# A change to a kernel

A Trainium2 kernel in raw Bass. Each change is traced through the code before it is run; then its result is given, and at the end why.

## The inputs

From the reference program:

~~~python
kernel_name = 'mk_vit_tower_cls_d4_tok_img256_r4_ffa447'
~~~

The reference program's inputs, by name, type and shape:

~~~text
x: float32 [2, 64, 128, 64]
cls_tok: float32 [1, 1, 64]
L0_tok_W: float32 [64, 1152]
L0_attn_x_mix: float32 [6, 64]
L0_attn_W_r: float32 [64, 64]
L0_attn_W_k: float32 [64, 64]
L0_attn_W_v: float32 [64, 64]
L0_attn_W_o: float32 [64, 64]
L0_attn_A_w: float32 [64, 64]
L0_attn_B_w: float32 [64, 64]
L0_attn_b_w: float32 [64]
L0_attn_A_a: float32 [64, 64]
L0_attn_B_a: float32 [64, 64]
L0_attn_b_a: float32 [64]
L0_attn_A_g: float32 [64, 128]
L0_attn_B_g: float32 [128, 64]
L0_attn_k_k: float32 [64]
L0_attn_k_a: float32 [64]
L0_attn_r_k: float32 [64]
L0_attn_gn_w: float32 [64]
L0_attn_gn_b: float32 [64]
L0_ffn_attention_mask: float32 [8, 1, 1, 1024]
L0_ffn_wr: float32 [64, 1]
L0_ffn_br: float32 [1]
L0_ffn_w1: float32 [64, 256]
L0_ffn_b1: float32 [256]
L0_ffn_w2: float32 [256, 64]
L0_ffn_b2: float32 [64]
L1_attn_Wq: float32 [64, 64]
L1_attn_bq: float32 [64]
L1_attn_Wk: float32 [64, 64]
L1_attn_bk: float32 [64]
L1_attn_Wv: float32 [64, 64]
L1_attn_bv: float32 [64]
L1_ffn_ln1_w: float32 [64]
L1_ffn_ln2_w: float32 [64]
L1_ffn_wq: float32 [64, 64]
L1_ffn_wk: float32 [32, 64]
L1_ffn_wv: float32 [32, 64]
L1_ffn_wo: float32 [64, 64]
L1_ffn_router_w: float32 [8, 64]
L1_ffn_w1: float32 [8, 170, 64]
L1_ffn_w2: float32 [8, 64, 170]
L1_ffn_w3: float32 [8, 170, 64]
L2_attn_w_qkv: float32 [192, 64]
L2_attn_w_proj: float32 [64, 64]
L2_attn_qn_w: float32 [2]
L2_attn_kn_w: float32 [2]
L2_ffn_router_w: float32 [32, 64]
L2_ffn_router_b: float32 [32]
L2_ffn_W1: float32 [32, 64, 16]
L2_ffn_b1: float32 [32, 16]
L2_ffn_W2: float32 [32, 16, 64]
L2_ffn_b2: float32 [32, 64]
L3_attn_wq: float32 [512, 65]
L3_attn_wv: float32 [512, 65]
L3_attn_wk: float32 [8, 64]
L3_attn_fanout_w: float32 [64, 65]
L3_attn_a2a: int32 [255]
L3_ffn_gate_w: float32 [64, 8]
L3_ffn_gate_b: float32 [8]
L3_ffn_w1: float32 [8, 64, 256]
L3_ffn_b1: float32 [8, 256]
L3_ffn_w2: float32 [8, 256, 64]
L3_ffn_b2: float32 [8, 64]
~~~

## The kernel

This version passes the check below. Parts that the changes do not touch are left out, as marked.

~~~python
from contextlib import ExitStack
import numpy as np
import concourse.bass as bass
from concourse import mybir
ALU = mybir.AluOpType
ACT = mybir.ActivationFunctionType
F32 = mybir.dt.float32
I32 = mybir.dt.int32
BF16 = mybir.dt.bfloat16
AX = mybir.AxisListType
B = 2
D = 64
SEQ = 1025
P = 114
NT = 9
T = B * NT
PADSEQ = P * NT
COLS = B * PADSEQ
GRP = 3 * P
NG = T // 3
LAST = P - 2
DECAY = -0.6065306597126334
MID = 56
# ... lines 24 to 27 left out
        self.eng, self.sem, self.n = eng, sem, 0
# ... lines 29 to 32 left out
def constants():
    c = {}
    ident = np.eye(128, dtype=np.float32)
    c["c_ident"] = ident
    c["c_ident2"] = np.concatenate([np.eye(64), np.eye(64)]).astype(np.float32)
# ... lines 38 to 41 left out
        for g in range(4):
            dft[g, slot, g] = (-np.sin(ang) if imag else np.cos(ang)) / 4.0
    dft = dft.reshape(72, 64)
    c["c_dft"] = dft.astype(np.float32)
    s = np.arange(P)[:, None]
# ... lines 47 to 54 stand in the diff
        lev.append(((s // (2 * l)) == (t // (2 * l))) & ((s // l) % 2 == 0) & ((t // l) % 2 == 1))
    halves = np.zeros((P, 8, 64), np.float32)
    for k, m in enumerate(lev[0:6] + [-lev[0].T.astype(np.float32), np.eye(P)]):
        halves[0:64, k] = m[0:64, 0:64]
        halves[64:P, k, 0:P - 64] = m[64:P, 64:P]
    c["c_halves"] = halves
    c["c_before"] = (t < s).astype(np.float32)
    rm = np.ones((P, 1), np.float32)
    rm[P - 1] = 0.0
    c["c_rowmask"] = rm
    fold = np.zeros((128, 240), np.float32)
# ... lines 66 to 100 left out
def bc(ap, n):
    return ap.unsqueeze(1).to_broadcast([ap.shape[0], n, ap.shape[1]])
# ... lines 103 to 107 left out
        self.ps = ctx.enter_context(nc.psum_tensor("ps", [128, 8, 512], F32))
        self.h = self.sb("h", [P, T, D])
        self.ident = self.sb("ident", [128, 128])
        self.written = nc.alloc_semaphore(name="out_written")
        self.sems = []
    def sb(self, name, shape, dt=F32, ctx=None):
        return (ctx or self.ctx).enter_context(self.nc.sbuf_tensor(name, shape, dt))
    def sem(self, name):
        self.sems.append(self.nc.alloc_semaphore(name=name))
        return self.sems[-1]
# ... lines 118 to 120 left out
            def _(pool):
                self.nc.clear_and_free_semaphores(self.sems)
# ... lines 123 to 125 left out
def transposes(nc, K, src, rows, cols, done, free=None):
# ... lines 127 to 135 left out
        ins = nc.tensor.transpose(K.ps[:, u // 3, (u % 3) * P:(u % 3 + 1) * P],
                                  x[:, 2 * u:2 * u + 2, :].rearrange("p a b -> p (a b)"), K.ident[0:P, 0:P])
        if u % 3 == 2:
            ins.then_inc(done, 1)
def layernorm_dve(nc, dve, link, x, out, tmp, st, var_ready, std_ready, eps=1e-5):
# ... lines 141 to 153 left out
def stage_embed(nc, K, A):
    with ExitStack() as ctx:
        sb = lambda n, s: K.sb("em_" + n, s, ctx=ctx)
        sem = lambda n: K.sem("em_" + n)
# ... lines 158 to 166 left out
        emb_ps, emb_sb, tr_ps, edge_ok = sem("emb_ps"), sem("emb_sb"), sem("tr_ps"), sem("edge_ok")
        h_ok = sem("h_ok")
        ps = K.ps
        x = A["x"]
        with nc.Block() as block:
            @block.sync
            def _(sp):
                W = A["L0_tok_W"].rearrange("(a g) (s c) -> g s a c", g=4, c=64)
# ... lines 175 to 181 left out
                sp.dma_start(K.ident[:], A["c_ident"]).then_inc(id_in, 16)
# ... lines 183 to 187 left out
            def _(act):
                for i in range(2):
                    act.wait_ge(wc_ps, i + 1)
                    nc.scalar.copy(Wc[:, :, 32 * i:32 * i + 32].rearrange("p l o -> p o l"),
                                   ps[:, 2 + i, :].rearrange("p (o l) -> p o l", l=16)).then_inc(wc_sb, 1)
                for g in range(NG):
                    act.wait_ge(tr_ps, g + 1)
                    nc.scalar.copy(K.h[:, 3 * g:3 * g + 3, :].rearrange("p a b -> p (a b)"),
                                   ps[0:P, g % 3, 0:192]).then_inc(h_ok, 1)
# ... lines 197 to 213 left out
            def _(pe):
# ... lines 215 to 220 left out
                def turn(g):
# ... lines 222 to 225 left out
                    ins.then_inc(tr_ps, 1)
                pe.wait_ge(wc_sb, 2)
                for b in range(2):
                    pe.wait_ge(x_in[b], 32)
                    pe.wait_ge(pad_ok, b + 1)
                    for l in range(16):
                        for half in range(2):
                            rows = slice(64 * half, 64 * half + 64)
# ... lines 234 to 248 left out
def stage_rwkv(nc, K, A):
    outer = ExitStack()
    with outer:
        sb = lambda n, s: K.sb("rw_" + n, s, ctx=outer)
        TM = sb("TM", [P, T, 384])
        pre = dict(rows=sb("rows", [P, 5, 64]), rel=sb("rel", [P, 2, P]), sums=sb("sums", [P, 2]),
                   mask4=sb("mask4", [P, 4, P]), half=sb("half", [P, 8, 64]),
                   scaled_in=K.sem("rw_scaled_in"), chunks_in=K.sem("rw_chunks_in"))
        rwkv_projections(nc, K, A, TM, pre)
        QT = sb("QT", [128, T, 3, P])
        BK = sb("BK", [P, T, 2, 64])
# ... lines 260 to 266 stand in the diff
        rwkv_output(nc, K, A, TM, O, bonus)
R_, K_, V_, G_, W_, A_ = (slice(64 * i, 64 * i + 64) for i in range(6))
def rwkv_projections(nc, K, A, TM, pre):
    with ExitStack() as ctx:
        sb = lambda n, s: K.sb("rp_" + n, s, ctx=ctx)
        sem = lambda n: K.sem("rp_" + n)
        ps, ident = K.ps, K.ident
        x2 = sb("x2", [P, T, 128])
        tmp = sb("tmp", [P, T, 64])
        st = sb("st", [P, 4, T])
        S = sb("S", [128, 2, PADSEQ + 1])
# ... lines 278 to 285 left out
        tr_ps, s_top, s_bot = sem("tr_ps"), sem("s_top"), sem("s_bottom")
# ... lines 287 to 290 left out
        with nc.Block() as block:
            @block.sync
            def _(sp):
                for half in range(2):
                    rows = slice(64 * half, 64 * half + 64)
                    for _, name, c, n in order:
                        sp.dma_start(WA[rows, c:c + n], A["L0_attn_" + name]).then_inc(w_in, 16)
                    with nc.allow_non_contiguous_dma(reason="six columns"):
                        sp.dma_start(mix[rows, :], A["L0_attn_x_mix"].rearrange("i d -> d i")).then_inc(mix_in, 16)
# ... lines 300 to 303 left out
                for i, n in enumerate(("b_w", "b_a", "k_k", "k_a", "r_k")):
                    sp.dma_start(pre["rows"][:, i, :], row(A["L0_attn_" + n], P)).then_inc(pre["scaled_in"], 16)
                sp.dma_start(pre["rel"][:], A["c_rel"]).then_inc(pre["scaled_in"], 16)
                sp.dma_start(pre["sums"][:], A["c_sums"]).then_inc(pre["scaled_in"], 16)
# ... lines 308 to 310 left out
            def _(pool):
                nc.gpsimd.memset(BB[:], 0.0).then_inc(z_ok, 1)
                pool.wait_ge(z_ok, 1)
                nc.gpsimd.memset(S[64:128, :, 0:1], 0.0).then_inc(z_ok, 1)
                pool.wait_ge(z_ok, 2)
                pool.wait_ge(x_ready, 1)
                nc.gpsimd.tensor_copy(x2[:, :, 64:128], x2[:, :, 0:64]).then_inc(x_twice, 1)
            @block.vector
            def _(dve):
# ... lines 320 to 328 left out
                for g in range(NG):
                    dve.wait_ge(tr_ps, g + 1)
# ... lines 331 to 336 left out
                for t in range(1, T, 2):
                    dve.wait_ge(tm_ps, t + 1)
                    nc.vector.tensor_copy(TM[:, t, :], ps[0:P, t % 8, 0:384]).then_inc(tm_dve, 1)
            @block.scalar
            def _(act):
                root_act(nc, act, st[:], var_ready, std_ready)
                for g in range(NG):
                    act.wait_ge(tr_ps, g + 1)
# ... lines 345 to 352 left out
                for t in range(0, T, 2):
                    act.wait_ge(tm_ps, t + 1)
                    nc.scalar.copy(TM[:, t, :], ps[0:P, t % 8, 0:384]).then_inc(tm_act, 1)
            @block.tensor
            def _(pe):
# ... lines 358 to 376 left out
                for t in range(T):
# ... lines 378 to 383 left out
                    c = slice(t * P, (t + 1) * P)
# ... lines 385 to 388 left out
def rwkv_scaled(nc, K, A, TM, QT, BK, Y, bonus, F, pre):
    with ExitStack() as ctx:
        sb = lambda n, s: K.sb("rs_" + n, s, ctx=ctx)
        sem = lambda n: K.sem("rs_" + n)
        ps, ident = K.ps, K.ident
        rows, rel, sums, c_in = pre["rows"], pre["rel"], pre["sums"], pre["scaled_in"]
        Bt, Kt = BK[:, :, 0], BK[:, :, 1]
        kk = sb("kk", [P, T, 64])
# ... lines 397 to 414 stand in the diff
            @block.vector
            def _(dve):
# ... lines 417 to 494 stand in the diff
        sb = lambda n, s: K.sb("rc_" + n, s, ctx=ctx)
        ps, ident = K.ps, K.ident
        sem = lambda n: K.sem("rc_" + n)
        M4 = sb("M4", [P, T, 4, P])
        XF = sb("XF", [P, T, P])
        mask4, half, c_in = pre["mask4"], pre["half"], pre["chunks_in"]
        sub, eye = half[:, 6], half[:, 7]
        flat = lambda a: a.rearrange("p a b -> p (a b)")
        LOW, HIGH, HB = slice(0, 64), slice(64, P), P - 64
        with ExitStack() as inner:
# ... lines 505 to 514 left out
            with nc.Block() as block:
# ... lines 516 to 575 left out
                def ident_add(dve, k):
# ... lines 577 to 580 left out
                    nc.vector.tensor_tensor(x, x, bc(eye, 12), ALU.add).then_inc(x0, 1)
# ... lines 582 to 610 left out
                def _(act):
                    for n in range(N):
                        act.wait_ge(t1_ps, n + 1)
                        if n >= GRPS:
                            act.wait_ge(dx_ps, n - GRPS + 1)
                        h = slice(0, P) if n < LAST else HIGH
                        nc.scalar.copy(flat(T1[h, n % GRPS]), ps[h, n % 4, 0:128]).then_inc(t1_sb, 1)
                @block.gpsimd
                def _(pool):
# ... lines 620 to 624 left out
                    for k in range(3):
# ... lines 626 to 631 left out
                        link(tt(NL[LOW, 0, s, :], M4[LOW, s, 0, LOW], bc(half[LOW, 1], 6), ALU.mult))
                        tt(NL[HIGH, 0, s, 0:HB], M4[HIGH, s, 0, HIGH], bc(half[HIGH, 1, 0:HB], 6),
                           ALU.mult).then_inc(nl_ok, 1)
                        pool.wait_ge(nl_ok, k + 1)
                    for lvl in range(1, len(LEVELS)):
                        if lvl >= 2:
                            pool.wait_ge(t1_ps, (lvl - 1) * GRPS)
                        link(tt(NL[LOW, lvl % 2], M4[LOW, :, 0, LOW], bc(half[LOW, lvl + 1], T), ALU.mult))
                        tt(NL[HIGH, lvl % 2, :, 0:HB], M4[HIGH, :, 0, HIGH], bc(half[HIGH, lvl + 1, 0:HB], T),
                           ALU.mult).then_inc(nl_ok, 1)
                        pool.wait_ge(nl_ok, lvl + 3)
                    pool.wait_ge(dx_ok, LAST)
# ... lines 644 to 654 stand in the diff
        with nc.Block() as block:
            @block.tensor
            def _(pe):
                for t in range(T):
                    ins = nc.tensor.matmul(ps[0:P, t // 6, (t % 6) * 64:(t % 6) * 64 + 64], M4[:, t, 2, :],
                                           TM[:, t, V_], start=True, stop=True)
                    if t % 6 == 5:
                        ins.then_inc(by_ps, 1)
                for g in range(NG):
                    pe.wait_ge(by_sb, g // 2 + 1)
                    if g >= 5:
                        pe.wait_ge(uz_sb, g - 4)
                    for t in range(3 * g, 3 * g + 3):
                        ins = nc.tensor.matmul(ps[0:P, 3 + g % 5, (t % 3) * 128:(t % 3) * 128 + 128], XF[:, t, :],
# ... lines 669 to 689 stand in the diff
                                lhs, rhs, start=(term == 0), stop=(term == (2 if c else 1)))
# ... lines 691 to 702 stand in the diff
                    for k in range(3):
                        ins = nc.tensor.transpose(ps[0:P, 5 + q, 128 * k:128 * k + 128], OF[:, q, k * P:(k + 1) * P],
                                                  ident[:])
                    ins.then_inc(ot_ps, 1)
            @block.scalar
            def _(act):
                for q in range(3):
                    act.wait_ge(by_ps, q + 1)
                    nc.scalar.copy(Y[:, 6 * q:6 * q + 6, 0:64],
                                   ps[0:P, q, 0:384].rearrange("p (a b) -> p a b", a=6)).then_inc(by_sb, 1)
# ... lines 713 to 718 stand in the diff
                for q in range(3):
                    act.wait_ge(ot_ps, q + 1)
# ... lines 721 to 741 stand in the diff
        sem = lambda n: K.sem("ro_" + n)
        ps = K.ps
        tmp = sb("tmp", [P, T, 64])
        on = sb("on", [P, T, 64])
# ... lines 746 to 750 left out
        c_in, chain, var_ready, std_ready = sem("c_in"), sem("chain"), sem("var"), sem("std")
        o_ok, tr_ps, tr_sb, y_ps = sem("o_ok"), sem("tr_ps"), sem("tr_sb"), sem("y_ps")
        with nc.Block() as block:
            @block.sync
            def _(sp):
                sp.dma_start(gn[:, 0, :], row(A["L0_attn_gn_w"], P)).then_inc(c_in, 16)
                sp.dma_start(gn[:, 1, :], row(A["L0_attn_gn_b"], P)).then_inc(c_in, 16)
                sp.wait_ge(z_ok, 1)
                for k in range(2):
                    sp.dma_start(Wo2[64 * k:64 * k + 64, 64 * k:64 * k + 64], A["L0_attn_W_o"]).then_inc(c_in, 16)
            @block.gpsimd
            def _(pool):
                nc.gpsimd.memset(Wo2[:], 0.0).then_inc(z_ok, 1)
            @block.vector
            def _(dve):
# ... lines 766 to 773 left out
                tt(on[:], on[:], TM[:, :, G_], ALU.mult).then_inc(o_ok, 1)
# ... lines 775 to 779 left out
            def _(act):
                root_act(nc, act, st[:], var_ready, std_ready)
                for q in range(3):
                    act.wait_ge(tr_ps, q + 1)
                    nc.scalar.copy(OT[:, q], ps[:, q, 0:GRP]).then_inc(tr_sb, 1)
            @block.tensor
            def _(pe):
                pe.wait_ge(o_ok, 1)
                pair_transposes(nc, K, on, tr_ps)
                pe.wait_ge(c_in, 64)
                for q in range(3):
                    pe.wait_ge(tr_sb, q + 1)
                    for k in range(3):
                        ins = nc.tensor.matmul(ps[0:P, 3 + q, 128 * k:128 * k + 128], OT[:, q, k * P:(k + 1) * P],
                                               Wo2[:], start=True, stop=True)
                    ins.then_inc(y_ps, 1)
def stage_depths(nc, K, A):
    KEEP = SEQ // 2 - 1
    with ExitStack() as ctx:
        sb = lambda n, s: K.sb("md_" + n, s, ctx=ctx)
        sem = lambda n: K.sem("md_" + n)
        ps = K.ps
        xn, tmp, st = sb("xn", [P, T, 64]), sb("tmp", [P, T, 64]), sb("st", [P, 4, T])
        wr = sb("wr", [P, 64])
        br = sb("br", [P, 1])
        before = sb("before", [P, P])
# ... lines 806 to 813 left out
        c_in, chain, var_ready, std_ready = sem("c_in"), sem("chain"), sem("var"), sem("std")
        x_ok, w_ok, tr_ps, tr_sb, row_ps, row_sb = (sem("x_ok"), sem("w_ok"), sem("tr_ps"), sem("tr_sb"),
                                                    sem("row_ps"), sem("row_sb"))
        hid_ps, hid_sb, y_ps, y_sb = sem("hid_ps"), sem("hid_sb"), sem("y_ps"), sem("y_sb")
        with nc.Block() as block:
            @block.sync
            def _(sp):
                sp.dma_start(wr[:], row(A["L0_ffn_wr"].rearrange("d o -> (d o)"), P)).then_inc(c_in, 16)
                sp.dma_start(br[:], row(A["L0_ffn_br"], P)).then_inc(c_in, 16)
                sp.dma_start(before[:], A["c_before"]).then_inc(c_in, 16)
                sp.dma_start(w1[:], A["L0_ffn_w1"]).then_inc(c_in, 16)
                sp.dma_start(w2[:], A["L0_ffn_w2"].rearrange("(k p) d -> p k d", p=128)).then_inc(c_in, 16)
                with nc.allow_non_contiguous_dma(reason="two columns"):
                    sp.dma_start(b1[:], A["L0_ffn_b1"].rearrange("(k p) -> p k", p=128)).then_inc(c_in, 16)
                sp.dma_start(b2[:], row(A["L0_ffn_b2"], 1)).then_inc(c_in, 16)
# ... lines 829 to 866 left out
            def _(act):
                root_act(nc, act, st[:], var_ready, std_ready)
                for g in range(NG):
                    act.wait_ge(tr_ps, g + 1)
                    nc.scalar.copy(XT[:, g * GRP:(g + 1) * GRP], ps[0:64, g, 0:GRP]).then_inc(tr_sb, 1)
# ... lines 872 to 880 left out
            def _(pe):
# ... lines 882 to 884 left out
                transposes(nc, K, lambda t: wc[:, t:t + 1].to_broadcast([P, P]), P, P, row_ps,
                           free=lambda g: pe.wait_ge(tr_sb, g + 1))
# ... lines 887 to 902 left out
def stage_linear(nc, K, A):
    H = 8
    with ExitStack() as ctx:
        sb = lambda n, s: K.sb("la_" + n, s, ctx=ctx)
        sem = lambda n: K.sem("la_" + n)
        ps = K.ps
        xn, tmp, st = sb("xn", [P, T, 64]), sb("tmp", [P, T, 64]), sb("st", [P, 4, T])
# ... lines 910 to 931 left out
        c_in, chain, var_ready, std_ready = sem("c_in"), sem("chain"), sem("var"), sem("std")
        x_ok, wt_ps, wt_sb, tr_ps, tr_sb = sem("x_ok"), sem("wt_ps"), sem("wt_sb"), sem("tr_ps"), sem("tr_sb")
# ... lines 934 to 945 left out
        with nc.Block() as block:
# ... lines 947 to 963 left out
            def _(pool):
                nc.gpsimd.memset(XE[:], 0.0).then_inc(ones_ok, 1)
                pool.wait_ge(ones_ok, 1)
                nc.gpsimd.memset(ones8[:], 1.0).then_inc(ones_ok, 1)
                pool.wait_ge(ones_ok, 2)
                nc.gpsimd.memset(v1[:, :, 128:129], 1.0).then_inc(ones_ok, 1)
                pool.wait_ge(ones_ok, 3)
                nc.gpsimd.memset(ve[:, 16:17], 1.0).then_inc(ones_ok, 1)
                pool.wait_ge(ones_ok, 4)
                nc.gpsimd.memset(XT[64:65, :], 1.0).then_inc(ones_ok, 1)
            @block.vector
            def _(dve):
# ... lines 976 to 980 left out
                for b in range(B):
                    dve.wait_ge(tr_sb, 3 * b + 3)
# ... lines 983 to 1006 left out
                tt(heads(D[:]), bc(gm[:], H), bcl(eye8, 16), ALU.mult).then_inc(d_ok, 1)
# ... lines 1008 to 1029 left out
                for b in range(B):
                    src = ps[:, 4, 8 * b:8 * b + 8].unsqueeze(1).to_broadcast([128, H, 8])
# ... lines 1032 to 1155 left out
def rms_dve(nc, dve, link, x, out, tmp, st, wrow, var_ready, std_ready, eps=1e-6):
# ... lines 1157 to 1163 left out
def stage_gqa(nc, K, A):
    with ExitStack() as ctx:
        x2 = K.sb("gq_x", [P, T, 64], ctx=ctx)
        W = ExpertWeights(K, ctx)
        gqa_attention(nc, K, A, x2, W)
        moe_top2(nc, K, A, x2, W)
class ExpertWeights:
    NE, FF = 8, 170
    HID = NE * FF
    NCH = -(-HID // 128)
    def __init__(self, K, ctx):
        self.rows = [min(128, self.HID - 128 * c) for c in range(self.NCH)]
        HID, NCH = self.HID, self.NCH
# ... lines 1177 to 1181 left out
    def inputs(self, K, ctx):
        HID, NCH = self.HID, self.NCH
# ... lines 1184 to 1195 left out
def gqa_attention(nc, K, A, x2, W):
    with ExitStack() as ctx:
        QT = K.sb("gq_QT", [99, 4, COLS], BF16, ctx=ctx)
# ... lines 1199 to 1207 left out
def gqa_prepare(nc, K, A, x2, Q6, QT, KT, V1, WoT, W):
    with ExitStack() as ctx:
        sb = lambda n, s, dt=F32: K.sb("ga_" + n, s, dt, ctx=ctx)
        sem = lambda n: K.sem("ga_" + n)
        ps = K.ps
        xh, tmp, st, st2 = sb("xh", [P, T, 64]), sb("tmp", [P, T, 64]), sb("st", [P, 4, T]), sb("st2", [P, 4, T])
# ... lines 1214 to 1224 left out
        c_in, chain, var_ready, std_ready = sem("c_in"), sem("chain"), sem("var"), sem("std")
        x_ok, wt_ps, wt_sb, tr_ps, tr_sb = sem("x_ok"), sem("wt_ps"), sem("wt_sb"), sem("tr_ps"), sem("tr_sb")
# ... lines 1227 to 1231 left out
        with nc.Block() as block:
# ... lines 1233 to 1253 left out
            def _(pool):
                nc.gpsimd.memset(WT[:], 0.0).then_inc(w_zero, 1)
                pool.wait_ge(w_zero, 1)
                nc.gpsimd.memset(WoT[:], 0.0).then_inc(w_zero, 1)
                pool.wait_ge(w_zero, 2)
                nc.gpsimd.memset(K6[:, :, :, 96:99], 1.0).then_inc(z_ok, 1)
                pool.wait_ge(z_ok, 1)
                nc.gpsimd.memset(Q6[:, :, :, 96:99], 0.0).then_inc(z_ok, 1)
                pool.wait_ge(z_ok, 2)
                nc.gpsimd.memset(V1[:], 1.0).then_inc(z_ok, 1)
# ... lines 1264 to 1304 left out
            def _(act):
# ... lines 1306 to 1309 left out
                for k in range(2):
                    rows = slice(64 * k, 64 * k + 64)
# ... lines 1312 to 1326 left out
            def _(pe):
# ... lines 1328 to 1342 left out
                for n in range(NTR):
# ... lines 1344 to 1348 left out
                    for j in range(3):
                        src = Q6[:, 3 * g + j, h] if h < 4 else K6[:, 3 * g + j, h - 4]
                        ins = nc.tensor.transpose(ps[0:99, n % 8, :].bitcast(BF16)[:, j * P:(j + 1) * P], src, identb[:])
                    ins.then_inc(t_ps, 1)
def gqa_maxima(nc, K, A, Q6, QT, KT, W):
    NH = 4
    with ExitStack() as ctx:
        sb = lambda n, s, dt=F32: K.sb("gm_" + n, s, dt, ctx=ctx)
        sem = lambda n: K.sem("gm_" + n)
        ps = K.ps
# ... lines 1359 to 1364 left out
        c_in, z_ok, chain, s_ps, max_ok, aug_ok, t_ps, t_act, t_dve = (
            sem("c_in"), sem("zeros"), sem("chain"), sem("s_ps"), sem("max_ok"), sem("aug_ok"), sem("t_ps"),
            sem("t_act"), sem("t_dve"))
# ... lines 1368 to 1378 left out
        with nc.Block() as block:
            @block.sync
            def _(sp):
                sp.dma_start(neg[:], A["c_negmask"]).then_inc(c_in, 16)
# ... lines 1383 to 1398 left out
            def _(dve):
# ... lines 1400 to 1403 left out
                for n in range(UNITS):
# ... lines 1405 to 1411 left out
                    nc.vector.tensor_tensor_reduce(out=junk[:, n % 8], in0=ps[0:P, b0 + i // 3, c:c + P], in1=neg[:],
                                                   scale=1.0, scalar=-3e38, op0=ALU.add, op1=ALU.max,
# ... lines 1414 to 1492 left out
def gqa_attend(nc, K, A, QT, KT, V1, WoT, x2):
# ... lines 1494 to 1504 left out
    with ExitStack() as ctx:
        sb = lambda n, s, dt=F32: K.sb("gt_" + n, s, dt, ctx=ctx)
        sem = lambda n: K.sem("gt_" + n)
        ps = K.ps
        PT = sb("PT", [P, 4, 2, GRP])
        Y = sb("Y", [128, 2, GRP])
        Yt = sb("Yt", [P, T, 4, 16])
        rec = sb("rec", [P, 2, 3, 4])
        YT = sb("YT", [128, 3, GRP])
        s_ps, exp_ok, mask_ok, av_ps, y_sb, yt_ps, y_ok = (sem("s_ps"), sem("exp_ok"), sem("mask_ok"), sem("av_ps"),
                                                           sem("y_sb"), sem("yt_ps"), sem("y_ok"))
        tr_ps, tr_sb, o_ps, chain = sem("tr_ps"), sem("tr_sb"), sem("o_ps"), sem("chain")
        with nc.Block() as block:
            @block.gpsimd
            def _(pool):
                for n, (b, c, j, hp) in enumerate(units):
                    if j >= 3 * c:
                        pool.wait_ge(exp_ok, n + 1)
                        d = PT[:, n % 4, :, 0:P]
                        nc.gpsimd.affine_select(out=d, in_=d, compare_op=ALU.is_ge, fill=0.0, base=0,
                                                pattern=[[0, 2], [1, P]], channel_multiplier=-1).then_inc(mask_ok, 1)
# ... lines 1526 to 1611 left out
def moe_top2(nc, K, A, x2, W):
    NE, HID, NCH, rows = W.NE, W.HID, W.NCH, W.rows
    KW = 96
    with ExitStack() as ctx:
        sb = lambda n, s, dt=F32: K.sb("mt_" + n, s, dt, ctx=ctx)
        sem = lambda n: K.sem("mt_" + n)
        ps = K.ps
        xf, tmp, st = sb("xf", [P, T, 128]), sb("tmp", [P, T, 64]), sb("st", [P, 4, T])
# ... lines 1620 to 1633 left out
        H = sb("H", [128, 4, GRP])
        OT = sb("OT", [128, 2, GRP])
        eye2 = sb("eye2", [128, 64])
        c_in, chain, var_ready, std_ready, pch = (sem("c_in"), sem("chain"), sem("var"), sem("std"),
                                                  sem("pool_chain"))
        x_ok, tr_ps, xa_sb, x_parts = sem("x_ok"), sem("tr_ps"), sem("xa_sb"), sem("x_parts")
# ... lines 1640 to 1646 left out
            def _(sp):
                sp.dma_start(lnw[:], row(A["L1_ffn_ln2_w"], P)).then_inc(c_in, 16)
                sp.dma_start(before8[:], A["c_before8"]).then_inc(c_in, 16)
                sp.dma_start(exf[:], A["c_expand"]).then_inc(c_in, 16)
            @block.gpsimd
            def _(pool):
                link = Chain(pool, pch)
                link(nc.gpsimd.memset(lp[:], 0.0))
                pool.wait_ge(c_in, 48)
                link(nc.gpsimd.tensor_copy(ex[:], exf[:]))
# ... lines 1657 to 1804 left out
        sb = lambda n, s, dt=F32: K.sb("pa_" + n, s, dt, ctx=ctx)
# ... lines 1806 to 1817 left out
        sb = lambda n, s, dt=F32: K.sb("pp_" + n, s, dt, ctx=ctx)
        sem = lambda n: K.sem("pp_" + n)
        ps = K.ps
        xn, tmp, st = sb("xn", [P, T, 64]), sb("tmp", [P, T, 64]), sb("st", [P, 4, T])
# ... lines 1822 to 1830 left out
        c_in, chain, var_ready, std_ready = sem("c_in"), sem("chain"), sem("var"), sem("std")
        x_ok, wt_ps, wt_sb, tr_ps, tr_sb, last_sb = (sem("x_ok"), sem("wt_ps"), sem("wt_sb"), sem("tr_ps"),
                                                     sem("tr_sb"), sem("last_sb"))
# ... lines 1834 to 1842 left out
            def _(sp):
                sp.dma_start(W3[:], A["L2_attn_w_qkv"].rearrange("(a o) d -> o a d", a=3)).then_inc(c_in, 16)
                sp.dma_start(wp[:], A["L2_attn_w_proj"]).then_inc(c_in, 16)
                sp.dma_start(qkw[:, 0], row(A["L2_attn_qn_w"], 128)).then_inc(c_in, 16)
                sp.dma_start(qkw[:, 1], row(A["L2_attn_kn_w"], 128)).then_inc(c_in, 16)
            @block.gpsimd
            def _(pool):
                nc.gpsimd.memset(zero[:], 0.0).then_inc(zero_ok, 1)
                nc.gpsimd.memset(V1[:], 1.0).then_inc(ones_ok, 1)
# ... lines 1852 to 1962 left out
def pairs_attend(nc, K, A, Q12, K12, V1, qk, Yt, YL):
    SCALE = float(np.float32(1.0 / np.sqrt(2)))
# ... lines 1965 to 1993 left out
    with ExitStack() as ctx:
        sb = lambda n, s, dt=F32: K.sb("pt_" + n, s, dt, ctx=ctx)
        sem = lambda n: K.sem("pt_" + n)
        ps = K.ps
        identb = sb("identb", [128, 128], BF16)
        keep = sb("keep", [128, 128])
        QT = sb("QT", [128, 2, 1024], BF16)
# ... lines 2001 to 2004 left out
        LP = sb("LP", [128, 2, 9, 96])
# ... lines 2006 to 2008 left out
        c_in, id_ok, turn_ps, turn_sb = sem("c_in"), sem("id_ok"), sem("turn_ps"), sem("turn_sb")
# ... lines 2010 to 2013 left out
            def _(sp):
                sp.dma_start(keep[:], A["c_keep"]).then_inc(c_in, 16)
# ... lines 2016 to 2168 left out
def pairs_project(nc, K, A, Yt, YL, wpT):
    with ExitStack() as ctx:
        sb = lambda n, s, dt=F32: K.sb("po_" + n, s, dt, ctx=ctx)
        sem = lambda n: K.sem("po_" + n)
        ps = K.ps
        YT = sb("YT", [64, 2, PADSEQ])
        yt_ps, yt_sb, last_ps, last_sb, o_ps = sem("yt_ps"), sem("yt_sb"), sem("last_ps"), sem("last_sb"), sem("o_ps")
        flat = YT[:].rearrange("p b t -> p (b t)")
# ... lines 2177 to 2197 left out
            def _(act):
                for g in range(4):
                    act.wait_ge(yt_ps, g + 1)
                    nc.scalar.copy(YT[:, g // 2, 512 * (g % 2):512 * (g % 2) + 512], ps[0:64, g, :]).then_inc(yt_sb, 1)
            @block.vector
            def _(dve):
                nc.vector.memset(YT[:, :, SEQ:PADSEQ], 0.0).then_inc(last_sb, 1)
                dve.wait_ge(last_ps, 1)
                nc.vector.tensor_copy(YT[:, :, SEQ - 1], ps[0:64, 4, 0:2]).then_inc(last_sb, 1)
                for g in range(NG):
                    dve.wait_ge(o_ps, g + 1)
                    hh = K.h[:, 3 * g:3 * g + 3, :].rearrange("p a b -> p (a b)")
                    nc.vector.tensor_tensor(hh, ps[0:P, (5 + g) % 8, 0:192], hh, ALU.add)
def routed(nc, K, A, pre, E, FF, names, capacity):
    BIG = 1e30
    HID = E * FF
    NCH = HID // 128
    rw, rb, w1n, b1n, w2n, b2n = names
    XR = 96
    RING = 8
    with ExitStack() as ctx:
        sb = lambda n, s, dt=F32: K.sb(pre + n, s, dt, ctx=ctx)
        sem = lambda n: K.sem(pre + n)
        ps = K.ps
        xo, tmp, st = sb("xo", [P, T, XR]), sb("tmp", [P, T, 64]), sb("st", [P, 4, T])
# ... lines 2223 to 2229 left out
        eye = sb("eye", [XR, E])
# ... lines 2231 to 2233 left out
        H = sb("H", [128, RING, GRP])
        OT = sb("OT", [128, 2, GRP])
        eye2 = sb("eye2", [128, 64])
        c_in, wz_ok, chain, var_ready, std_ready = sem("c_in"), sem("wz_ok"), sem("chain"), sem("var"), sem("std")
        x_ok, tr_ps, tr_sb, w1_ok, rw_ps, rw_sb = (sem("x_ok"), sem("tr_ps"), sem("tr_sb"), sem("w1_ok"),
                                                   sem("rw_ps"), sem("rw_sb"))
# ... lines 2240 to 2247 left out
            e_ok, le_ok, oh_ok, cum_ps = sem("e_ok"), sem("le_ok"), sem("oh_ok"), sem("cum_ps")
# ... lines 2249 to 2271 left out
            def _(pool):
                nc.gpsimd.memset(xo[:, :, 64:XR], 0.0).then_inc(z_ok, 1)
                pool.wait_ge(z_ok, 1)
                nc.gpsimd.memset(W1[64:XR], 0.0).then_inc(z_ok, 1)
                pool.wait_ge(z_ok, 2)
                nc.gpsimd.memset(b2[64:XR], 0.0).then_inc(z_ok, 1)
# ... lines 2278 to 2449 left out
        sb = lambda n, s, dt=F32: K.sb("ds_" + n, s, dt, ctx=ctx)
# ... lines 2451 to 2465 left out
        sb = lambda n, s, dt=F32: K.sb("dp_" + n, s, dt, ctx=ctx)
        sem = lambda n: K.sem("dp_" + n)
        ps = K.ps
        tmp, st = sb("tmp", [P, T, 64]), sb("st", [P, 4, T])
# ... lines 2470 to 2483 left out
        c_in, z_ok, chain, var_ready, std_ready = sem("c_in"), sem("zeros"), sem("chain"), sem("var"), sem("std")
# ... lines 2485 to 2506 left out
            def _(pool):
                nc.gpsimd.memset(XG1[64:65], 1.0).then_inc(z_ok, 1)
                pool.wait_ge(z_ok, 1)
                nc.gpsimd.memset(XG1[64:65, :, NSEL:SELP], 0.0).then_inc(z_ok, 1)
# ... lines 2511 to 2624 left out
            def _(sp):
                sp.dma_start(win[:], A["c_window"]).then_inc(c_in, 16)
                sp.dma_start(own[:], A["c_own"]).then_inc(c_in, 16)
# ... lines 2628 to 2683 left out
            def _(pool):
                for n, (u, k, m) in enumerate(groups):
                    if by[n] == "P":
                        if n >= RING:
                            pool.wait_ge(red_ps, n - RING + 1)
                        for q in range(4):
                            s = 64 * k + 16 * q + m
                            ins = nc.gpsimd.tensor_scalar(AD[:, n % RING, q], QH[:, u], KH[:, u, s:s + 1], None,
                                                          ALU.max)
                        ins.then_inc(ad_pool, 1)
# ... lines 2694 to 2742 left out
            def _(pool):
                nc.gpsimd.memset(YT[64:65], 1.0).then_inc(one_ok, 1)
# ... lines 2745 to 2764 left out
            def _(act):
                for g in range(NG):
                    act.wait_ge(s_ps, g + 1)
                    nc.scalar.activation(flat(sig, g), ps[0:P, g, 0:192], ACT.Sigmoid, scale=1.702).then_inc(sig_ok, 1)
                for g in range(NG):
                    act.wait_ge(tr_ps, g + 1)
                    nc.scalar.copy(YT[0:64, g * GRP:(g + 1) * GRP], ps[0:64, g, 0:GRP]).then_inc(tr_sb, 1)
            @block.vector
            def _(dve):
                nc.vector.tensor_tensor(K.h[:], K.h[:], xn[:, :, 0:64], ALU.add).then_inc(x_ok, 1)
                for g in range(NG):
                    dve.wait_ge(sig_ok, g + 1)
                    nc.vector.tensor_tensor(flat(y, g), ps[0:P, g, 0:192], flat(sig, g), ALU.mult).then_inc(y_ok, 1)
                dve.wait_ge(x_ok, 1)
                for g in range(NG):
                    dve.wait_ge(o_ps, g + 1)
                    nc.vector.tensor_tensor(flat(K.h, g), ps[0:P, g, 0:192], flat(K.h, g), ALU.add)
# ... lines 2782 to 2793 left out
            def _(sp):
                for b in range(B):
                    sp.dma_start(out[b, 0:8 * P, :].rearrange("(t p) d -> p t d", p=P),
                                 K.h[:, b * NT:b * NT + 8, :]).then_inc(written, 16)
                    sp.dma_start(out[b, 8 * P:SEQ, :], K.h[0:P - 1, b * NT + 8, :]).then_inc(written, 16)
                sp.wait_ge(written, 64)
# ... lines 2800 to 2814 left out
~~~

## The check

Each version is built for the chip and then run in the instruction-level simulator with its race detector on. The run must end, and the outputs must be finite and agree with the reference within bounds. A version can fail by a data race, a semaphore race, a deadlock, NaN or inf, wrong values, a read of memory that it has not written, or a refusal by the build. The simulator fills memory that was never written with NaN and refuses most reads of bytes that still belong to an earlier tile.

## Change 1, to the kernel above

~~~diff
--- before.py
+++ after.py
@@ -47,8 +47,8 @@
     t = np.arange(P)[None, :]
     mid = (s <= MID).astype(np.float64)
     rel = np.stack([(s <= t) - mid, (s < t) - mid], 1)
-    c["c_rel"] = rel.astype(np.float32)
-    c["c_sums"] = np.concatenate([s <= MID, s > MID], 1).astype(np.float32)
+    c["c_rel"] = (DECAY * rel).astype(np.float32)
+    c["c_sums"] = (DECAY * np.concatenate([s <= MID, s > MID], 1)).astype(np.float32)
     c["c_mask4"] = np.stack([-(s < t).astype(float), (s <= t), -(s < t).astype(float), (s <= t)], 1).astype(np.float32)
     lev = []
     for l in (1,) + LEVELS:
@@ -260,7 +260,7 @@
         Bt, Kt = BK[:, :, 0], BK[:, :, 1]
         Y = sb("Y", [P, T, 128])
         bonus = sb("bonus", [P, T])
-        F = sb("F", [64, T])
+        F = sb("F", [128, NT])
         rwkv_scaled(nc, K, A, TM, QT, BK, Y, bonus, F, pre)
         O = sb("O", [P, T, 64])
         rwkv_chunks(nc, K, A, TM, QT, Bt, Kt, Y, F, O, pre)
@@ -397,18 +397,19 @@
         tmp = sb("tmp", [P, T, 64])
         tmp2 = sb("tmp2", [P, T, 64])
         b_ = sb("b", [P, T, 64])
-        Rt = sb("Rt", [P, T, 64])
-        KK = sb("KK", [P, T, 64])
+        Rt2 = sb("Rt", [P, T, 2, 64])
+        KK2 = sb("KK", [P, T, 2, 64])
+        Rt, KK = Rt2[:, :, 0], KK2[:, :, 0]
         E1 = sb("E1", [P, T, 64])
         E2 = sb("E2", [P, T, 64])
         E3 = sb("E3", [P, T, 64])
         st = sb("st", [P, 4, T])
-        lm = sb("lm", [64, T, 2])
+        lm = sb("lm", [128, NT, 2])
         chain, achain = sem("chain"), sem("achain")
-        biased, gated, nsq, nroot, logw_ok, cum_ps = (sem("biased"), sem("gated"), sem("nsq"), sem("nroot"),
-                                                      sem("logw"), sem("cum_ps"))
-        e_ok, scaled, tr_ps, tr_act, tr_dve, lm_ps = (sem("exps"), sem("scaled"), sem("tr_ps"), sem("tr_act"),
-                                                      sem("tr_dve"), sem("lm_ps"))
+        w_bias, a_bias, gated, nsq, nroot, cum_ps = (sem("w_bias"), sem("a_bias"), sem("gated"), sem("nsq"),
+                                                     sem("nroot"), sem("cum_ps"))
+        e_ok, scaled, tr_ps, tr_sb, lm_ps = sem("exps"), sem("scaled"), sem("tr_ps"), sem("tr_sb"), sem("lm_ps")
+        kk_twice, r_twice = sem("kk_twice"), sem("r_twice")
         f_sum, f_ok = sem("f_sum"), sem("f_ok")
         flat = lambda a: a.rearrange("p a b -> p (a b)")
         with nc.Block() as block:
@@ -417,78 +418,81 @@
                 link = Chain(dve, chain)
                 tt, stt = nc.vector.tensor_tensor, nc.vector.scalar_tensor_tensor
                 dve.wait_ge(c_in, 112)
-                tt(TM[:, :, W_], TM[:, :, W_], bc(rows[:, 0], T), ALU.add).then_inc(biased, 1)
-                tt(TM[:, :, A_], TM[:, :, A_], bc(rows[:, 1], T), ALU.add).then_inc(biased, 1)
+                tt(TM[:, :, W_], TM[:, :, W_], bc(rows[:, 0], T), ALU.add).then_inc(w_bias, 1)
                 link(tt(kk[:], TM[:, :, K_], bc(rows[:, 2], T), ALU.mult))
                 link(tt(tmp[:], kk[:], kk[:], ALU.mult))
                 nc.vector.tensor_reduce(st[:, 0, :], tmp[:], AX.X, ALU.add).then_inc(nsq, 1)
                 dve.wait_ge(gated, 2)
-                nc.vector.tensor_scalar(TM[:, :, W_], TM[:, :, W_], DECAY, None, ALU.mult).then_inc(logw_ok, 1)
+                link(stt(tmp[:], TM[:, :, A_], -1.0, bc(rows[:, 3], T), ALU.add, ALU.mult))
+                link(stt(TM[:, :, K_], tmp[:], 1.0, TM[:, :, K_], ALU.add, ALU.mult))
                 dve.wait_ge(nroot, 1)
                 link(nc.vector.tensor_scalar(st[:, 1, :], st[:, 1, :], 1e-12, None, ALU.max))
                 link(nc.vector.reciprocal(st[:, 2, :], st[:, 1, :]))
                 link(tt(kk[:], kk[:], bcl(st[:, 2, :], 64), ALU.mult))
+                dve.wait_ge(e_ok, 1)
+                tt(KK, kk[:], E3[:], ALU.mult).then_inc(scaled, 1)
+                dve.wait_ge(e_ok, 2)
+                tt(Rt, TM[:, :, R_], E1[:], ALU.mult).then_inc(scaled, 1)
                 link(tt(b_[:], kk[:], TM[:, :, A_], ALU.mult))
-                link(stt(tmp[:], TM[:, :, A_], -1.0, bc(rows[:, 3], T), ALU.add, ALU.mult))
-                link(stt(TM[:, :, K_], tmp[:], 1.0, TM[:, :, K_], ALU.add, ALU.mult))
+                dve.wait_ge(e_ok, 3)
+                tt(Bt, b_[:], E2[:], ALU.mult).then_inc(scaled, 1)
+                tt(Kt, TM[:, :, K_], E2[:], ALU.mult).then_inc(scaled, 1)
+                dve.wait_ge(lm_ps, 1)
+                link(nc.vector.tensor_copy(flat(lm[:]), ps[:, 6, 0:2 * NT]))
+                link(nc.vector.tensor_copy(F[:], lm[:, :, 1]))
+                tt(F[:, 0:NT - 1], lm[:, 0:NT - 1, 1], lm[:, 1:NT, 0], ALU.add).then_inc(f_sum, 1)
                 link(tt(tmp[:], TM[:, :, K_], bc(rows[:, 4], T), ALU.mult))
                 link(tt(tmp2[:], tmp[:], TM[:, :, R_], ALU.mult))
                 link(nc.vector.tensor_reduce(bonus[:], tmp2[:], AX.X, ALU.add))
-                dve.wait_ge(e_ok, 3)
-                tt(KK[:], kk[:], E3[:], ALU.mult).then_inc(scaled, 1)
-                tt(Rt[:], TM[:, :, R_], E1[:], ALU.mult).then_inc(scaled, 1)
-                tt(Bt, b_[:], E2[:], ALU.mult).then_inc(scaled, 1)
-                tt(Kt, TM[:, :, K_], E2[:], ALU.mult).then_inc(scaled, 1)
-                dve.wait_ge(scaled, 4)
-                nc.vector.tensor_scalar(Y[:, :, 64:128], KK[:], -1.0, None, ALU.mult)
-                dve.wait_ge(lm_ps, 1)
-                link(nc.vector.tensor_copy(flat(lm[:]), ps[0:64, 6, 0:2 * T]))
-                link(nc.vector.tensor_copy(F[:], lm[:, :, 1]))
-                for b in range(2):
-                    tt(F[:, b * NT:b * NT + NT - 1], lm[:, b * NT:b * NT + NT - 1, 1],
-                       lm[:, b * NT + 1:b * NT + NT, 0], ALU.add).then_inc(f_sum, 1)
-                for t in range(1, T, 2):
-                    dve.wait_ge(tr_ps, t + 1)
-                    nc.vector.tensor_copy(QT[:, t].rearrange("p a b -> p (a b)"),
-                                          ps[:, t % 4, 0:GRP]).then_inc(tr_dve, 1)
+            @block.gpsimd
+            def _(pool):
+                pool.wait_ge(c_in, 112)
+                nc.gpsimd.tensor_tensor(TM[:, :, A_], TM[:, :, A_], bc(rows[:, 1], T), ALU.add).then_inc(a_bias, 1)
+                pool.wait_ge(scaled, 1)
+                nc.gpsimd.tensor_copy(KK2[:, :, 1], KK).then_inc(kk_twice, 1)
             @block.scalar
             def _(act):
-                act.wait_ge(biased, 2)
+                act.wait_ge(w_bias, 1)
                 nc.scalar.activation(TM[:, :, W_], TM[:, :, W_], ACT.Sigmoid).then_inc(gated, 1)
+                act.wait_ge(a_bias, 1)
                 nc.scalar.activation(TM[:, :, A_], TM[:, :, A_], ACT.Sigmoid).then_inc(gated, 1)
                 act.wait_ge(nsq, 1)
                 nc.scalar.activation(st[:, 1, :], st[:, 0, :], ACT.Sqrt).then_inc(nroot, 1)
+                three = lambda a: flat(a[:]).rearrange("p (a b) -> p a b", a=3)
+                act.wait_ge(cum_ps, 3)
+                nc.scalar.activation(three(E3), ps[0:P, 3:6, 0:384], ACT.Exp).then_inc(e_ok, 1)
                 act.wait_ge(cum_ps, 6)
-                three = lambda a: flat(a[:]).rearrange("p (a b) -> p a b", a=3)
                 nc.scalar.activation(three(E1), ps[0:P, 0:3, 0:384], ACT.Exp).then_inc(e_ok, 1)
                 nc.scalar.activation(three(E2), ps[0:P, 0:3, 0:384], ACT.Exp, scale=-1.0).then_inc(e_ok, 1)
-                nc.scalar.activation(three(E3), ps[0:P, 3:6, 0:384], ACT.Exp).then_inc(e_ok, 1)
-                act.wait_ge(f_sum, 2)
+                act.wait_ge(scaled, 2)
+                nc.scalar.copy(Rt2[:, :, 1], Rt).then_inc(r_twice, 1)
+                for t in range(T):
+                    act.wait_ge(tr_ps, t + 1)
+                    nc.scalar.copy(flat(QT[:, t]), ps[:, t % 4, 0:GRP]).then_inc(tr_sb, 1)
+                nc.scalar.activation(Y[:, :, 64:128], KK, ACT.Identity, scale=-1.0)
+                act.wait_ge(f_sum, 1)
                 nc.scalar.activation(F[:], F[:], ACT.Exp).then_inc(f_ok, 1)
-                for t in range(0, T, 2):
-                    act.wait_ge(tr_ps, t + 1)
-                    nc.scalar.copy(QT[:, t].rearrange("p a b -> p (a b)"), ps[:, t % 4, 0:GRP]).then_inc(tr_act, 1)
             @block.tensor
             def _(pe):
                 pe.wait_ge(c_in, 112)
-                pe.wait_ge(logw_ok, 1)
-                for m in range(2):
+                pe.wait_ge(gated, 1)
+                for m in (1, 0):
                     for q in range(3):
                         nc.tensor.matmul(ps[0:P, 3 * m + q, 0:384], rel[:, m, :], TM[:, 6 * q:6 * q + 6, W_],
                                          start=True, stop=True).then_inc(cum_ps, 1)
-                for t in range(T):
-                    ins = nc.tensor.matmul(ps[0:64, 6, 2 * t:2 * t + 2], TM[:, t, W_], sums[:], start=True, stop=True)
+                for c in range(NT):
+                    for b in range(2):
+                        ins = nc.tensor.matmul(ps[64 * b:64 * b + 64, 6, 2 * c:2 * c + 2], TM[:, b * NT + c, W_],
+                                               sums[:], start=True, stop=True)
                 ins.then_inc(lm_ps, 1)
+                pe.wait_ge(kk_twice, 1)
+                pe.wait_ge(r_twice, 1)
                 pe.wait_ge(scaled, 4)
                 for t in range(T):
                     if t >= 4:
-                        pe.wait_ge(tr_dve if t % 2 else tr_act, (t - 4) // 2 + 1)
-                    for j, src in enumerate((KK, Rt)):
-                        for h in range(2):
-                            nc.tensor.matmul(ps[64 * h:64 * h + 64, t % 4, j * P:(j + 1) * P], src[:, t, :],
-                                             ident[0:P, 0:P], start=True, stop=True)
-                    ins = nc.tensor.transpose(ps[:, t % 4, 2 * P:3 * P], BK[:, t].rearrange("p a b -> p (a b)"),
-                                              ident[0:P, 0:P])
+                        pe.wait_ge(tr_sb, t - 3)
+                    for j, src in enumerate((KK2, Rt2, BK)):
+                        ins = nc.tensor.transpose(ps[:, t % 4, j * P:(j + 1) * P], flat(src[:, t]), ident[0:P, 0:P])
                     ins.then_inc(tr_ps, 1)
 def rwkv_chunks(nc, K, A, TM, QT, Bt, Kt, Y, F, O, pre):
     with ExitStack() as ctx:
@@ -644,11 +648,13 @@
                     link(nc.gpsimd.tensor_copy(XF[LOW, :, LOW], XC[LOW, :, 1, :]))
                     link(nc.gpsimd.tensor_copy(XF[HIGH, :, HIGH], XC[HIGH, :, 1, 0:HB]))
         UZ = sb("UZ", [P, T, 128])
-        GI = sb("GI", [64, T, 64])
-        HF = sb("HF", [64, T, 64])
-        R2 = sb("R2", [64, T, P])
-        M = sb("M", [64, T, 64])
+        GI = sb("GI", [128, NT, 64])
+        HF = sb("HF", [128, NT, 64])
+        R2 = sb("R2", [128, NT, P])
+        M = sb("M", [128, NT, 64])
         OF = sb("OF", [128, 3, GRP])
+        eye = sb("eye", [128, 64])
+        eye_ok, hf_sb = sem("eye"), sem("hf_sb")
         of_sb, ot_ps = sem("of_sb"), sem("ot_ps")
         by_ps, by_sb, uz_ps, uz_sb = sem("bv_ps"), sem("bv_sb"), sem("uz_ps"), sem("uz_sb")
         g_ps, g_sb, m_ps, m_sb, o_ps = sem("g_ps"), sem("g_sb"), sem("m_ps"), sem("m_sb"), sem("o_ps")
@@ -669,21 +675,31 @@
                                                Y[:, t, :], start=True, stop=True)
                     ins.then_inc(uz_ps, 1)
                 pe.wait_ge(uz_sb, NG)
-                for t in range(T):
-                    if t >= 4:
-                        pe.wait_ge(g_sb, 3 * (t - 3))
-                    o = ps[0:64, t % 4, :]
-                    z = UZ[:, t, 64:128]
-                    nc.tensor.matmul(o[:, 0:64], z, Bt[:, t], start=True, stop=True)
-                    nc.tensor.matmul(o[:, 64:128], Bt[:, t], UZ[:, t, 0:64], start=True, stop=False)
-                    nc.tensor.matmul(o[:, 64:128], Kt[:, t], TM[:, t, V_], start=False, stop=True)
-                    nc.tensor.matmul(o[:, 128:128 + P], z, M4[:, t, 1, :], start=True, stop=True).then_inc(g_ps, 1)
-                pe.wait_ge(g_sb, 3 * T)
+                for c in range(NT):
+                    if c >= 4:
+                        pe.wait_ge(g_sb, c - 3)
+                        pe.wait_ge(hf_sb, c - 3)
+                    both = [(b * NT + c, ps[64 * b:64 * b + 64, c % 4, :]) for b in range(2)]
+                    for t, o in both:
+                        nc.tensor.matmul(o[:, 0:64], UZ[:, t, 64:128], Bt[:, t], start=True, stop=True)
+                    for t, o in both:
+                        nc.tensor.matmul(o[:, 64:128], Bt[:, t], UZ[:, t, 0:64], start=True, stop=False,
+                                         skip_group_check=True)
+                    for t, o in both:
+                        nc.tensor.matmul(o[:, 64:128], Kt[:, t], TM[:, t, V_], start=False, stop=True,
+                                         skip_group_check=True)
+                    for t, o in both:
+                        ins = nc.tensor.matmul(o[:, 128:128 + P], UZ[:, t, 64:128], M4[:, t, 1, :], start=True,
+                                               stop=True)
+                    ins.then_inc(g_ps, 1)
+                pe.wait_ge(g_sb, NT)
+                pe.wait_ge(hf_sb, NT)
                 def outputs(c):
                     for term in range(3 if c else 2):
                         for t in (c, NT + c):
+                            r = slice(64 * (t // NT), 64 * (t // NT) + 64)
                             lhs, rhs = ((UZ[:, t, 0:64], M4[:, t, 1, :]), (TM[:, t, V_], M4[:, t, 3, :]),
-                                        (M[:, t, :], R2[:, t, :]))[term]
+                                        (M[r, c, :], R2[r, c, :]))[term]
                             pair = t // 2
                             ins = nc.tensor.matmul(
                                 ps[64 * (t % 2):64 * (t % 2) + 64, pair // 3, (pair % 3) * P:(pair % 3 + 1) * P],
@@ -691,12 +707,13 @@
                     return ins
                 outputs(0)
                 for c in range(1, NT - 1):
+                    pe.wait_ge(m_sb, c)
                     for b in range(2):
-                        pe.wait_ge(m_sb, 2 * c + b - 1)
-                        nc.tensor.matmul(ps[0:64, 4 + b, 0:64], GI[:, b * NT + c, :], M[:, b * NT + c, :],
-                                         start=True, stop=True).then_inc(m_ps, 1)
+                        r = slice(64 * b, 64 * b + 64)
+                        ins = nc.tensor.matmul(ps[r, 4, 0:64], GI[r, c, :], M[r, c, :], start=True, stop=True)
+                    ins.then_inc(m_ps, 1)
                     outputs(c)
-                pe.wait_ge(m_sb, 2 * (NT - 1))
+                pe.wait_ge(m_sb, NT - 1)
                 outputs(NT - 1).then_inc(o_ps, 1)
                 for q in range(3):
                     pe.wait_ge(of_sb, q + 1)
@@ -713,6 +730,11 @@
                 for g in range(NG):
                     act.wait_ge(uz_ps, g + 1)
                     nc.scalar.copy(flat(UZ[:, 3 * g:3 * g + 3, :]), ps[0:P, 3 + g % 5, 0:384]).then_inc(uz_sb, 1)
+                for c in range(NT):
+                    act.wait_ge(g_ps, c + 1)
+                    act.wait_ge(g_sb, c + 1)
+                    nc.scalar.activation(HF[:, c, :], ps[:, c % 4, 64:128], ACT.Identity,
+                                         scale=F[:, c:c + 1]).then_inc(hf_sb, 1)
                 act.wait_ge(o_ps, 1)
                 for q in range(3):
                     nc.scalar.copy(OF[:, q], ps[:, q, 0:GRP]).then_inc(of_sb, 1)
@@ -721,21 +743,23 @@
                     nc.scalar.copy(flat(O[:, 6 * q:6 * q + 6, :]), ps[0:P, 5 + q, 0:384])
             @block.vector
             def _(dve):
-                for t in range(T):
-                    dve.wait_ge(g_ps, t + 1)
-                    o = ps[0:64, t % 4, :]
-                    nc.vector.tensor_tensor(GI[:, t, :], o[:, 0:64], ident[0:64, 0:64], ALU.add).then_inc(g_sb, 1)
-                    nc.vector.tensor_scalar(HF[:, t, :], o[:, 64:128], F[:, t:t + 1], None, ALU.mult).then_inc(g_sb, 1)
-                    nc.vector.tensor_tensor(R2[:, t, :], o[:, 128:128 + P], QT[0:64, t, 1, :], ALU.add).then_inc(g_sb, 1)
-                dve.wait_ge(g_sb, 3 * T)
-                for b in range(2):
-                    nc.vector.tensor_copy(M[:, b * NT + 1, :], HF[:, b * NT, :]).then_inc(m_sb, 1)
+                nc.vector.tensor_tensor(eye[:], ident[:, 0:64], ident[:, 64:128], ALU.add).then_inc(eye_ok, 1)
+                dve.wait_ge(eye_ok, 1)
+                for c in range(NT):
+                    dve.wait_ge(g_ps, c + 1)
+                    o = ps[:, c % 4, :]
+                    nc.vector.tensor_tensor(GI[:, c, :], o[:, 0:64], eye[:], ALU.add)
+                    for b in range(2):
+                        r = slice(64 * b, 64 * b + 64)
+                        ins = nc.vector.tensor_tensor(R2[r, c, :], o[r, 128:128 + P], QT[r, b * NT + c, 1, :], ALU.add)
+                    ins.then_inc(g_sb, 1)
+                dve.wait_ge(g_sb, NT)
+                dve.wait_ge(hf_sb, NT)
+                nc.vector.tensor_copy(M[:, 1, :], HF[:, 0, :]).then_inc(m_sb, 1)
                 for c in range(1, NT - 1):
-                    for b in range(2):
-                        t = b * NT + c
-                        dve.wait_ge(m_ps, 2 * c + b - 1)
-                        nc.vector.scalar_tensor_tensor(M[:, t + 1, :], ps[0:64, 4 + b, 0:64], F[:, t:t + 1],
-                                                       HF[:, t, :], ALU.mult, ALU.add).then_inc(m_sb, 1)
+                    dve.wait_ge(m_ps, c)
+                    nc.vector.scalar_tensor_tensor(M[:, c + 1, :], ps[:, 4, 0:64], F[:, c:c + 1], HF[:, c, :],
+                                                   ALU.mult, ALU.add).then_inc(m_sb, 1)
 def rwkv_output(nc, K, A, TM, O, bonus):
     with ExitStack() as ctx:
         sb = lambda n, s: K.sb("ro_" + n, s, ctx=ctx)
~~~

### Trace

1. The diff in order:
- `c_rel` and `c_sums` gain the factor `DECAY`.
- `F` becomes `[128, NT]`.
- In `rwkv_scaled`, `Rt2`/`KK2` are `[P, T, 2, 64]` and `lm` is `[128, NT, 2]`. New semaphores are `w_bias`, `a_bias`, `tr_sb`, `kk_twice`, `r_twice`; `biased`, `logw_ok`, `tr_act`, `tr_dve` go.
- The DVE order changes, a gpsimd body appears, ACT takes all `QT` copies and the negated `KK`, and PE uses banks 0-5, 6, then 0-3 with three transposes per `t`.
- In `rwkv_chunks`, `GI, HF, R2, M` are `[128, NT, ...]`. New are `eye`, `eye_ok`, `hf_sb`; the two batches share banks `c % 4` and bank 4 by partition halves.

2. Is the decay lost when `TM[:, :, W_]` is no longer multiplied? Its printed consumers are the `rel` and `sums` matmuls, and both constants now carry `DECAY`. Neither product changes apart from rounding.

3. First DVE, Pool and ACT steps. W_ is biased by DVE and `w_bias` goes to 1, then the sigmoid runs and `gated` becomes 1. Pool biases A_ on SBUF operands after `c_in` 112, and ACT waits for `a_bias` 1. DVE waits `gated` 2 before reading A_. PE waits only `gated` 1, which on ACT's in-order queue is the W_ sigmoid, the one it needs.

4. Does the `stt(tmp[:], ...)` after `gated` 2 overwrite `tmp` while `tensor_reduce(st[:, 0, :], tmp[:], ...)` reads it? Formerly `nroot`, which follows `nsq`, stood between. Now only DVE queue order does. The Trainium skill states that VectorE is a strict FIFO and that the next op does not start until the pipe empties; its same-engine warning concerns a read after a write. Here the read is first, so the old values have been consumed. It closes by queue order, with some doubt left about the detector. Every read after write nearby is chained: `tmp`, then K_, then the `st` rows, then `kk`.

5. Cumulative sums. PE writes m=1 to banks 3,4,5 (`cum_ps` 3), then m=0 to banks 0,1,2 (`cum_ps` 6). ACT reads `ps[0:P, 3:6]` at 3 and banks 0-2 at 6. Meanwhile PE works in banks 0-2, then 6, so no bank is shared. `e_ok` 1 means E3, 2 means E1, 3 means E2; DVE waits 1 before using E3, 2 before E1, 3 before E2. The meanings match.

6. `lm`: c=0 writes bank 6 columns 0:2 on partitions 0-63 and 64-127, c=4 columns 8:10, c=8 columns 16:18. So `ps[:, 6, 0:18]` is fully written before `lm_ps` 1. `F` is copied whole, chained, then columns 0..7 become `lm[c,1] + lm[c+1,0]`; column 8 keeps `lm[8,1]`. `f_sum` reaches 1 and ACT waits 1.

7. Copies and transposes. Pool fills `KK2[:, :, 1]` after `scaled` 1 (KK done), and ACT fills `Rt2[:, :, 1]` after `scaled` 2. PE waits on both copies and `scaled` 4, which covers `BK` and, through DVE's `e_ok` 3, the end of ACT's reads of banks 0-5. `flat(src[:, t])` is `[114, 128]`, giving `[128, 114]`; three of them fill 342 columns of one bank. For t=4 the wait is `tr_sb` 1 (copy of t=0), for t=17 it is 14 (copy of t=13, bank 1). The ring is closed. Rows 64-127 of the first two planes hold the second copy, as before.

8. Cycle check: ACT's t=0 copy needs PE, PE needs `scaled` 4 plus the Pool copy, DVE needs `e_ok` 3, which ACT issued earlier. `f_sum` comes from DVE without any wait on `QT`. No cycle. `Y`'s upper half reads `KK`, finished at `scaled` 1, and the block ends before `Y` is used.

9. Name `eye`: `rwkv_chunks` had `eye = half[:, 7]`, read inside `ident_add`. Could that closure pick up the new tensor? The rebinding follows the close of `inner` and its Block, so those instructions are already made. The new one is `ident[:, 0:64] + ident[:, 64:128]`, two stacked identities, waited through `eye_ok`. The semaphore and tensor both get the string `rc_eye`; nothing printed shows a shared namespace.

10. State matrices. For c=0, b=0 writes partitions 0-63 and b=1 64-127 of bank 0. Both H groups are open at once in columns 64:128: start b0, start b1, add b0, add b1. Would the second start erase the first's bits? The Trainium skill's PSUM page confines the clearing to the bank times the quadrants written, here 2 and 3 against 0 and 1. The sums survive, and `skip_group_check` is on those matmuls.

11. Readers of that bank: DVE does `GI` and two `R2` halves, the last raising `g_sb` to c+1. ACT waits `g_ps` c+1 and `g_sb` c+1 before reading it for `HF`, so DVE and ACT never meet there. PE at c=4 waits `g_sb` 1 and `hf_sb` 1; at c=8, both 5, the release of c=4, bank 0. Earlier users of banks 0-3 are drained by `uz_sb` 6. `GI` has no increment, but the same FIFO completes it before the `R2` that signals. `R2[64:128]` reads `QT[64:128, 9+c, 1]`, the duplicate of step 7.

12. Recurrence: M[:,1] comes from HF[:,0], `m_sb` 1. c=1: PE waits 1, writes both halves of bank 4, `m_ps` 1; DVE writes M[:,2], `m_sb` 2. c=4: PE waits 4, so DVE has finished the c=3 read of bank 4. c=7: `m_ps` 7 gives M[:,8], `m_sb` 8 = NT-1. Batch rows r match in `GI`, `M`, `F`, `HF` and `R2`.

13. Row tiles: the third output term for b=1 uses partitions 64-127. At c=1, t=1 goes to partitions 64-127 of bank 0 and t=10 to 0-63 of bank 1. At c=8, t=8 lands in bank 1 and t=17 in bank 2. Bank 4's two writes use different partition halves. Different row tiles do not meet in one bank and quadrant within a pair.

14. Space: the scaled phase adds 9216 bytes for the doubled tensors, to a printed sum of about 133 KB; the chunk tensors shrink. Three more semaphores net.

15. Weighing: no failure was followed to its end. The riskiest new access is the pair of interleaved H accumulations in one bank, closed by the quadrant-wise clearing for `ps[64 * b:64 * b + 64, c % 4, :]`. The `tmp` overwrite of step 4 is next, resting on DVE order. The forecast is that the version passes.

Verdict before the run: it passes the check (chance of passing: 82 in 100).

### Result

The version failed with a data race.

~~~text
RaceCondition: Single-core race (core 0)
WRITE(rs_tmp) without proper synchronization with prior op READ(rs_tmp) which is DVE instruction #51, but this WRITE is only synchronized with DVE instructions through #50.
Prior Instruction I-535 : DVE TensorReduce wait:S[rs_chain]>=2 out=[dt.float32@rs_st_set:[[72, 114], [1, 18]]] in=[dt.float32@rs_tmp_set:[[1152, 114], [64, 18], [1, 64]]] op=AluOpType.add axis=AxisListType.X  update:S[rs_nsq]++1
Current Instruction I-537 : DVE TensorScalarPtr wait:S[rs_gated]>=2 out=[dt.float32@rs_tmp_set:[[1152, 114], [1, 1152]]] in=[dt.float32@rw_TM_set+320:[[6912, 114], [384, 18], [1, 64]], -1, dt.float32@rw_rows_set+192:[[320, 114], [0, 18], [1, 64]]] op0=AluOpType.add reverse0=False op1=AluOpType.mult reverse1=False apply_transpose=False is_tensor_scalar_addr=False is_scalar_tensor_tensor=True is_tensor_tensor_scan=False negate_second_output=False  update:S[rs_chain]++1
~~~

## Trying a fix

Step 4 found this overwrite. DVE #51 is the `tensor_reduce` reading `rs_tmp`; the current `TensorScalarPtr`, I-537, waits for `gated` 2 but is synchronized only through #50. Queue order does not suffice. A DVE wait for the reduce's own `nsq` 1 must precede it.

~~~diff
--- before.py
+++ after.py
@@ -423,4 +423,5 @@
                 link(tt(tmp[:], kk[:], kk[:], ALU.mult))
                 nc.vector.tensor_reduce(st[:, 0, :], tmp[:], AX.X, ALU.add).then_inc(nsq, 1)
+                dve.wait_ge(nsq, 1)
                 dve.wait_ge(gated, 2)
                 link(stt(tmp[:], TM[:, :, A_], -1.0, bc(rows[:, 3], T), ALU.add, ALU.mult))
~~~

The reduce raises `nsq` on completion, so the wait orders its read of `tmp` before the new write. The reduce depends only on earlier chained DVE work, so no cycle arises, and no count or space changes. Later writes of `tmp` follow a linked reader. The remaining risk is a fault hidden behind this one, chiefly in the interleaved H groups or the shared name `rc_eye`; the printed waits around both look sound. Chance of passing: 85 in 100.

The patched version passed the check.

The run confirms that `dve.wait_ge(nsq, 1)` closes the reported race and that no further fault showed; the patched version was not run on a chip. The patch cures the fault. It gives up only the chance for DVE to begin the `stt` into `tmp` before the reduce has completed; the rest of the change stays. Moving `dve.wait_ge(nroot, 1)` above that `stt` would also order the pair, but was not run.

## Why change 1 failed

The deciding rule comes from the message: an overwrite needs a wait or an explicit drain that covers the earlier read, even when both are on DVE. Before the change, `dve.wait_ge(nroot, 1)` stood before the first overwrite of `tmp`, and ACT raises `nroot` only after `nsq` 1.

On a chip, harm looks unlikely, because the Trainium skill's PSUM page gives VectorE a strict FIFO. The VectorE page's measured same-engine hazards are reads after writes, and it adds that an op that is not held starts earlier. It does not settle this overwrite after a read, and that was not run.

The trace in hindsight. Step 4 went wrong. It found the exact pair, saw that `nroot` no longer stood between, and closed with "It closes by queue order". It assumed that the detector accepts DVE order for an overwrite after a read.

The VectorE page was also cited too strongly. It calls the DRAIN a start-to-start gap and says an op that is not held starts earlier. The step's "does not start until the pipe empties" left that out.

The printed code pointed the other way. The reduce carries `then_inc(nsq, 1)` and not `link`, and no other DVE op stands between it and the overwrite, so only something behind `nsq` could cover it. `dve.wait_ge(gated, 2)` leads back to `w_bias` and `a_bias`, both independent of it. The `link` chains on neighbouring DVE ops showed that same-queue order was not relied on for a read after a write; they left the overwrite after a read open.

Step 15 then ranked this pair second to the PSUM accumulation, where the patched version met no fault. The 9216 bytes and three net semaphores of step 14 hold on a recount.

To carry over. When a reorder moves a scratch overwrite ahead of a wait, trace each remaining wait back to its increments and check that one of them follows the last read of that scratch; for this checker, sharing the DVE queue does not count.
